# Three-phase graph network forward pass with normalisation, gathers, segment sums and MLPs

A Trainium2 kernel in raw Bass, and a series of changes to it. Each change is traced through the code, then its result is given.

The kernel groups edges by destination tile, scattering them to new slots only when `unsorted` is above zero, then counts node degrees with one-hot matmuls and runs three aggregation phases over the node tiles. In each phase the Pool queue gathers source rows into a 14-slot `ring`, the vector engine builds one-hot matrices in `hot`, and the tensor engine sums the rows of a tile into `p_sum` and multiplies by the layer weights. The scalar engine loads each tile's own row block, moves transposed data out of PSUM, applies activations and stores the next phase's table or the output. The sync engine loads inputs, stages source indices and passes gather completions on through `arrived`. All order between engines, and most order within one, comes from explicit semaphores with counts computed from the phase, tile and group numbers.

## The inputs

The reference program's inputs, by name, type and shape:

~~~text
x: float32 [6250, 256]
src: int32 [100000]
dst: int32 [100000]
L0_gnn_W: float32 [256, 256]
L0_gnn_b: float32 [256]
L1_gnn_W1a: float32 [256, 512]
L1_gnn_b1a: float32 [512]
L1_gnn_W1b: float32 [512, 512]
L1_gnn_b1b: float32 [512]
L1_gnn_W2a: float32 [512, 512]
L1_gnn_b2a: float32 [512]
L1_gnn_W2b: float32 [512, 256]
L1_gnn_b2b: float32 [256]
L1_gnn_eps1: float32 []
L1_gnn_eps2: float32 []
~~~

## The kernel

This version passes the check below.

~~~python
from contextlib import ExitStack
import concourse.bass as bass
from concourse import mybir
F32 = mybir.dt.float32
BF16 = mybir.dt.bfloat16
I32 = mybir.dt.int32
ALU = mybir.AluOpType
ACT = mybir.ActivationFunctionType
AX = mybir.AxisListType
P = 128
LN_EPS = 1e-5
CHUNKS_PER_GROUP = 2
RING = 14
SEGMENT = 7
def gnn_program(nc, x, src, dst, w0, b0, w1a, b1a, w1b, b1b, w2a, b2a, w2b, b2b, eps1, eps2, out):
    nodes, dim = x.shape
    edges = src.shape[0]
    hid = w1a.shape[1]
    tiles = -(-nodes // P)
    full = nodes // P
    last_rows = nodes - full * P
    group_edges = CHUNKS_PER_GROUP * P
    groups = -(-edges // group_edges)
    groups += -groups % RING
    chunks = groups * CHUNKS_PER_GROUP
    slots = chunks * P
    turns = groups // RING
    segments = groups // SEGMENT
    seg_chunks = SEGMENT * CHUNKS_PER_GROUP
    items = groups + tiles - 1
    phase_chunks = items * CHUNKS_PER_GROUP
    kd, kh = dim // P, hid // P
    row_blocks = 7
    block_rows = chunks // row_blocks
    check_rows = 125
    check_cols = edges // check_rows
    sort_unroll = 8
    stat_tiles = 7
    deg_unroll = 8
    assert block_rows <= P and chunks % row_blocks == 0 and check_rows * check_cols == edges
    assert tiles % stat_tiles == 0 and chunks % deg_unroll == 0 and check_cols % sort_unroll == 0
    assert RING == 2 * SEGMENT and hid * 4 == 2048 and CHUNKS_PER_GROUP == 2
    widths = [dim, dim, hid]
    grouped_src = nc.dram_tensor("grouped_src", [slots], I32).ap()
    grouped_dst = nc.dram_tensor("grouped_dst", [slots], I32).ap()
    tables = [nc.dram_tensor(f"table{n}", [tiles * P, w], F32).ap() for n, w in enumerate(widths)]
    ctx = ExitStack()
    with ctx:
        def sb(name, shape, dt=F32):
            return ctx.enter_context(nc.sbuf_tensor(name, shape, dt))
        def ps(name, shape):
            return ctx.enter_context(nc.psum_tensor(name, shape, F32))
        def sem(name):
            return ctx.enter_context(nc.semaphore(name))
        xs = sb("xs", [P, tiles, dim])
        ring = sb("ring", [P, RING, CHUNKS_PER_GROUP, hid])
        first_table = ring[:, :, :, :].rearrange("p a b d -> p (a b d)")[:, 0:tiles * dim] \
            .rearrange("p (t d) -> p t d", d=dim)
        ring_flat = ring[:, :, :, :].rearrange("p a b d -> p (a b d)")
        lent = [0]
        def lend(rows, *free, dt=F32):
            size = 1
            for f in free:
                size *= f
            part = ring_flat[0:rows, lent[0]:lent[0] + size]
            lent[0] += size
            part = part if dt is F32 else part.bitcast(dt)
            if len(free) == 2:
                return part.rearrange("p (a b) -> p a b", a=free[0])
            return part.rearrange("p (a b c) -> p a b c", a=free[0], b=free[1]) if len(free) == 3 else part
        w0_sb = sb("w0_sb", [P, kd, dim])
        w1a_sb = sb("w1a_sb", [P, kd, hid])
        w1b_sb = sb("w1b_sb", [P, kh, hid])
        w2a_sb = sb("w2a_sb", [P, kh, hid])
        w2b_sb = sb("w2b_sb", [P, kh, dim])
        b0_sb = sb("b0_sb", [P, dim])
        b1b_sb = sb("b1b_sb", [P, hid])
        b2b_sb = sb("b2b_sb", [P, dim])
        b1a_sb = sb("b1a_sb", [P, kh])
        b2a_sb = sb("b2a_sb", [P, kh])
        self_scale = sb("self_scale", [P, 3])
        eps_sb = sb("eps_sb", [P, 2])
        ident = sb("ident", [P, P])
        ones = sb("ones", [P, P])
        earlier = sb("earlier", [P, P])
        lane = sb("lane", [P, P])
        lane_bf = sb("lane_bf", [P, P], BF16)
        tile_number = sb("tile_number", [P, tiles])
        tile_base = sb("tile_base", [P, tiles])
        seg_end = sb("seg_end", [1, segments])
        zero_row = sb("zero_row", [1, P + 512], BF16)
        pad_src = sb("pad_src", [1, slots - edges], I32)
        pad_dst = sb("pad_dst", [1, slots - edges], I32)
        rows_i = lend(block_rows, 2, row_blocks, P, dt=I32)
        rows_f = lend(block_rows, 4, row_blocks, P)
        hi_i = lend(block_rows, row_blocks, P, dt=I32)
        lo_i = lend(block_rows, row_blocks, P, dt=I32)
        src_i = sb("src_i", [P, chunks], I32)
        dst_f = sb("dst_f", [P, chunks])
        hi_f = sb("hi_f", [P, chunks])
        lo_f = sb("lo_f", [P, chunks])
        staged_src = sb("staged_src", [P, 2, seg_chunks], I32)
        hi_hot = sb("hi_hot", [P, deg_unroll, tiles], BF16)
        lo_hot = sb("lo_hot", [P, deg_unroll, P], BF16)
        hi_columns = sb("hi_columns", [P, deg_unroll])
        deg = sb("deg", [P, tiles])
        dinv = sb("dinv", [P, tiles])
        deg_root = sb("deg_root", [P, tiles])
        zeros_t = sb("zeros_t", [P, tiles])
        edges_to = sb("edges_to", [P, tiles])
        edges_to_i = sb("edges_to_i", [1, tiles], I32)
        bounds = sb("bounds", [1, tiles + 1], I32)
        bounds_f = sb("bounds_f", [1, tiles])
        ended = sb("ended", [1, segments, tiles - 1])
        ended_n = sb("ended_n", [1, segments])
        free_at = sb("free_at", [1, segments])
        free_at_i = sb("free_at_i", [1, segments], I32)
        stats = sb("stats", [P, tiles, 6])
        moments = sb("moments", [P, tiles, 2])
        var_eps = sb("var_eps", [P, tiles])
        std = sb("std", [P, tiles])
        rstd = sb("rstd", [P, tiles])
        shift = sb("shift", [P, tiles])
        rstd_dinv = sb("rstd_dinv", [P, tiles])
        shift_dinv = sb("shift_dinv", [P, tiles])
        stats1 = sb("stats1", [P, 6])
        moments1 = sb("moments1", [P, 2])
        norm1 = sb("norm1", [P, 4])
        hot = sb("hot", [P, CHUNKS_PER_GROUP, P])
        own = sb("own", [P, hid])
        z = sb("z", [P, hid])
        zT = sb("zT", [P, kh, P])
        aT = sb("aT", [P, kh, P])
        u = sb("u", [P, hid])
        h_again = sb("h_again", [P, dim])
        result = sb("result", [P, hid])
        cur = lend(check_rows, check_cols, dt=I32)
        nxt = lend(check_rows, check_cols, dt=I32)
        sort_a = lend(check_rows, check_cols)
        sort_b = lend(check_rows, check_cols)
        sort_c = lend(check_rows, check_cols)
        sort_d = lend(check_rows, check_cols)
        slot_i = lend(check_rows, check_cols, dt=I32)
        raw_src = lend(check_rows, check_cols, dt=I32)
        falls = sb("falls", [check_rows, 1])
        unsorted = sb("unsorted", [1, 1], I32)
        per_row = sb("per_row", [check_rows, tiles])
        before = sb("before", [check_rows, 3, tiles])
        scatter_in = sb("scatter_in", [check_rows, 3, sort_unroll], I32)
        p_sum = ps("p_sum", [P, 512])
        p_zT = ps("p_zT", [P, 512])
        p_a = ps("p_a", [P, 512])
        p_y = ps("p_y", [P, 512])
        p_turn = ps("p_turn", [P, 2, 512])
        p_deg = ps("p_deg", [P, 512])
        p_misc = ps("p_misc", [P, 512])
        x_loaded = sem("x_loaded")
        weights_loaded = sem("weights_loaded")
        edges_loaded = sem("edges_loaded")
        edges_copied = sem("edges_copied")
        pads_set = sem("pads_set")
        nxt_filled = sem("nxt_filled")
        consts = sem("consts")
        falls_ready = sem("falls_ready")
        falls_total = sem("falls_total")
        flag_ready = sem("flag_ready")
        per_row_ready = sem("per_row_ready")
        before_ready = sem("before_ready")
        slots_ready = sem("slots_ready")
        raw_src_loaded = sem("raw_src_loaded")
        scatter_staged = sem("scatter_staged")
        scattered = sem("scattered")
        edges_grouped = sem("edges_grouped")
        rows_loaded = sem("rows_loaded")
        rows_split = sem("rows_split")
        turned = sem("turned")
        turned_out = sem("turned_out")
        hi_staged = sem("hi_staged")
        hi_ready = sem("hi_ready")
        lo_ready = sem("lo_ready")
        hot_counted = sem("hot_counted")
        deg_summed = sem("deg_summed")
        deg_ready = sem("deg_ready")
        tile_totals = sem("tile_totals")
        bounds_ready = sem("bounds_ready")
        root_ready = sem("root_ready")
        var_ready = sem("var_ready")
        std_ready = sem("std_ready")
        norm_ready = sem("norm_ready")
        table_computed = sem("table_computed")
        table_stored = sem("table_stored")
        staged = [sem(f"staged{n}") for n in range(2)]
        gathered = [sem(f"gathered{n}") for n in range(RING)]
        arrived = sem("arrived")
        hot_ready = sem("hot_ready")
        chunks_summed = sem("chunks_summed")
        sum_ready = sem("sum_ready")
        own_loaded = sem("own_loaded")
        z_ready = sem("z_ready")
        zT_turned = sem("zT_turned")
        zT_ready = sem("zT_ready")
        a_summed = sem("a_summed")
        a_ready = sem("a_ready")
        y_summed = sem("y_summed")
        y_taken = sem("y_taken")
        h_again_ready = sem("h_again_ready")
        x1_ready = sem("x1_ready")
        var1_ready = sem("var1_ready")
        std1_ready = sem("std1_ready")
        norm1_ready = sem("norm1_ready")
        u_ready = sem("u_ready")
        result_ready = sem("result_ready")
        result_stored = sem("result_stored")
        waited = sem("waited")
        sort_steps = sem("sort_steps")
        v_step = sem("v_step")
        block = ctx.enter_context(nc.Block())
        def col(t):
            return bass.ds(t, 1)
        def wait_first(eng, semaphore, value):
            eng.wait_ge(semaphore, value)
            eng.sem_inc(waited, 1)
        def group_range(eng, t):
            first = eng.value_load(bounds[0:1, bass.ds(t, 1)], min_val=0, max_val=groups - 1)
            last = eng.value_load(bounds[0:1, bass.ds(t + 1, 1)], min_val=0, max_val=groups - 1)
            return first, last
        @block.sync
        def _(eng):
            eng.wait_ge(nxt_filled, 1)
            body = (check_rows - 1) * check_cols
            eng.dma_start(cur[:, :], dst.rearrange("(p c) -> p c", p=check_rows)).then_inc(edges_loaded, 16)
            eng.dma_start(nxt[0:check_rows - 1, :], dst[1:1 + body].rearrange("(p c) -> p c", p=check_rows - 1)) \
               .then_inc(edges_loaded, 16)
            eng.dma_start(nxt[check_rows - 1:check_rows, 0:check_cols - 1],
                          dst[1 + body:edges].rearrange("(p c) -> p c", p=1)).then_inc(edges_loaded, 16)
            eng.dma_start(grouped_src[0:edges].rearrange("(p c) -> p c", p=16),
                          src.rearrange("(p c) -> p c", p=16)).then_inc(edges_copied, 16)
            eng.dma_start(grouped_dst[0:edges].rearrange("(p c) -> p c", p=16),
                          dst.rearrange("(p c) -> p c", p=16)).then_inc(edges_copied, 16)
            eng.wait_ge(pads_set, 2)
            eng.dma_start(grouped_src[edges:slots].rearrange("(p c) -> p c", p=1), pad_src[:, :]) \
               .then_inc(edges_copied, 16)
            eng.dma_start(grouped_dst[edges:slots].rearrange("(p c) -> p c", p=1), pad_dst[:, :]) \
               .then_inc(edges_copied, 16)
            eng.dma_start(raw_src[:, :], src.rearrange("(p c) -> p c", p=check_rows)).then_inc(raw_src_loaded, 16)
            eng.wait_ge(edges_copied, 64)
            eng.wait_ge(edges_grouped, 1)
            eng.dma_start(rows_i[:, 0, :, :], grouped_dst.rearrange("(b r c) -> r b c", b=row_blocks, c=P)) \
               .then_inc(rows_loaded, 16)
            eng.dma_start(rows_i[:, 1, :, :], grouped_src.rearrange("(b r c) -> r b c", b=row_blocks, c=P)) \
               .then_inc(rows_loaded, 16)
            for tile, w, k in ((w0_sb, w0, kd), (w1a_sb, w1a, kd), (w1b_sb, w1b, kh), (w2a_sb, w2a, kh),
                               (w2b_sb, w2b, kh)):
                eng.dma_start(tile[:, :, :], w.rearrange("(k p) n -> p k n", p=P)).then_inc(weights_loaded, 16)
            for tile, b in ((b0_sb, b0), (b1b_sb, b1b), (b2b_sb, b2b)):
                eng.dma_start(tile[:, :], b.partition_broadcast(P)).then_inc(weights_loaded, 16)
            for tile, b in ((b1a_sb, b1a), (b2a_sb, b2a)):
                eng.dma_start(tile[:, :], b).then_inc(weights_loaded, 16)
            for n, e in enumerate((eps1, eps2)):
                eng.dma_start(eps_sb[:, n:n + 1], e.partition_broadcast(P)).then_inc(weights_loaded, 16)
            eng.wait_ge(turned_out, 4)
            eng.wait_ge(bounds_ready, 1)
            for ph in range(3):
                def stage(seg, half):
                    eng.dma_start(staged_src[:, half, :], src_i[:, bass.ds(seg * seg_chunks, seg_chunks)]) \
                       .then_inc(staged[half], 16)
                def pass_on(turn, half):
                    for g in range(half * SEGMENT, (half + 1) * SEGMENT):
                        eng.wait_ge(gathered[g], (turn + 1 + turns * ph) * 16 * CHUNKS_PER_GROUP)
                        eng.sem_inc(arrived, 1)
                stage(0, 0)
                stage(1, 1)
                with eng.Fori(0, turns - 1) as turn:
                    for half in range(2):
                        pass_on(turn, half)
                        seg = turn * 2 + half
                        free = eng.value_load(free_at_i[0:1, bass.ds(seg, 1)], min_val=0, max_val=phase_chunks + 2)
                        eng.wait_ge(chunks_summed, free + phase_chunks * ph)
                        stage(seg + 2, half)
                for half in range(2):
                    pass_on(turns - 1, half)
                eng.wait_ge(chunks_summed, 2 + phase_chunks * (ph + 1))
        @block.gpsimd
        def _(eng):
            eng.memset(nxt[:, :], nodes).then_inc(nxt_filled, 1)
            eng.memset(pad_src[:, :], 0).then_inc(pads_set, 1)
            eng.memset(pad_dst[:, :], -1).then_inc(pads_set, 1)
            eng.memset(ones[:, :], 1.0).then_inc(consts, 1)
            eng.iota(lane_bf[:, :], pattern=[[1, P]], base=0, channel_multiplier=0,
                     allow_small_or_imprecise_dtypes=True).then_inc(consts, 1)
            eng.iota(tile_number[:, :], pattern=[[1, tiles]], base=0, channel_multiplier=0,
                     allow_small_or_imprecise_dtypes=True).then_inc(consts, 1)
            eng.wait_ge(consts, 1)
            eng.affine_select(out=ident[:, :], in_=ones[:, :], compare_op=ALU.is_equal, fill=0.0, base=0,
                              pattern=[[-1, P]], channel_multiplier=1).then_inc(consts, 1)
            eng.affine_select(out=earlier[:, :], in_=ones[:, :], compare_op=ALU.is_gt, fill=0.0, base=0,
                              pattern=[[1, P]], channel_multiplier=-1).then_inc(consts, 1)
            eng.iota(lane[:, :], pattern=[[1, P]], base=0, channel_multiplier=0,
                     allow_small_or_imprecise_dtypes=True).then_inc(consts, 1)
            eng.iota(tile_base[:, :], pattern=[[P, tiles]], base=0, channel_multiplier=0,
                     allow_small_or_imprecise_dtypes=True).then_inc(consts, 1)
            eng.iota(seg_end[:, :], pattern=[[SEGMENT, segments]], base=SEGMENT - 1, channel_multiplier=0,
                     allow_small_or_imprecise_dtypes=True).then_inc(consts, 1)
            eng.memset(zero_row[:, :], 0.0).then_inc(consts, 1)
            eng.memset(zeros_t[:, :], 0.0).then_inc(consts, 1)
            eng.wait_ge(flag_ready, 1)
            flag = eng.value_load(unsorted[0:1, 0:1], min_val=0, max_val=edges)
            eng.wait_ge(edges_copied, 64)
            eng.wait_ge(raw_src_loaded, 16)
            with eng.If(flag > 0):
                eng.wait_ge(slots_ready, 1)
                with eng.Fori(0, check_cols // sort_unroll) as n:
                    eng.wait_ge(scattered, n * (32 * sort_unroll))
                    for k, tile in enumerate((slot_i, raw_src, cur)):
                        eng.tensor_copy(scatter_in[:, k, :], tile[:, bass.ds(n * sort_unroll, sort_unroll)]) \
                           .then_inc(scatter_staged, 1)
                    eng.wait_ge(scatter_staged, (n + 1) * 3)
                    eng.sem_inc(waited, 1)
                    for c in range(sort_unroll):
                        for k, table in ((1, grouped_src), (2, grouped_dst)):
                            eng.indirect_dma_start(
                                out=table.rearrange("(n a) -> n a", a=1),
                                out_offset=bass.IndirectOffsetOnAxis(ap=scatter_in[:, 0, c:c + 1], axis=0),
                                in_=scatter_in[:, k, c:c + 1], in_offset=None).then_inc(scattered, 16)
                eng.wait_ge(scattered, check_cols * 32)
                eng.sem_inc(waited, 1)
            eng.sem_inc(edges_grouped, 1)
            eng.wait_ge(turned_out, 2)
            with eng.Fori(0, chunks // deg_unroll) as n:
                wait_first(eng, hi_ready, n * deg_unroll)
                eng.tensor_copy(hi_columns[:, :], hi_f[:, bass.ds(n * deg_unroll, deg_unroll)]) \
                   .then_inc(hi_staged, 1)
                wait_first(eng, hi_staged, n + 1)
                for c in range(deg_unroll):
                    wait_first(eng, hot_counted, n * deg_unroll + c + 1)
                    eng.tensor_scalar(hi_hot[:, c, :], tile_number[:, :], hi_columns[:, c:c + 1], None,
                                      ALU.is_equal).then_inc(hi_ready, 1)
            for ph, width in enumerate(widths):
                if ph == 0:
                    eng.wait_ge(table_stored, 16 * (tiles // stat_tiles))
                else:
                    eng.wait_ge(result_stored, 16 * tiles * ph)
                with eng.Fori(0, turns) as turn:
                    for half in range(2):
                        eng.wait_ge(staged[half], (turn + 1 + turns * ph) * 16)
                        eng.sem_inc(waited, 1)
                        for c in range(seg_chunks):
                            g = half * SEGMENT + c // CHUNKS_PER_GROUP
                            eng.indirect_dma_start(
                                out=ring[:, g, c % CHUNKS_PER_GROUP, 0:width], out_offset=None, in_=tables[ph],
                                in_offset=bass.IndirectOffsetOnAxis(ap=staged_src[:, half, c:c + 1], axis=0)) \
                               .then_inc(gathered[g], 16)
        @block.vector
        def _(eng):
            steps = [0]
            def step(ins):
                steps[0] += 1
                ins.then_inc(v_step, 1)
                eng.wait_ge(v_step, steps[0])
            eng.memset(xs[:, full, :], 0.0).then_inc(x_loaded, 1)
            eng.wait_ge(edges_loaded, 48)
            step(eng.tensor_tensor(sort_a[:, :], nxt[:, :], cur[:, :], ALU.is_lt))
            eng.tensor_reduce(falls[:, :], sort_a[:, :], axis=AX.X, op=ALU.add).then_inc(falls_ready, 1)
            eng.wait_ge(falls_total, 1)
            step(eng.tensor_copy(unsorted[:, :], p_misc[0:1, 0:1]))
            eng.sem_inc(flag_ready, 1)
            flag = eng.value_load(unsorted[0:1, 0:1], min_val=0, max_val=edges)
            with eng.If(flag > 0):
                sorting = [steps[0]]
                def sort_step(ins):
                    sorting[0] += 1
                    ins.then_inc(sort_steps, 1)
                    eng.wait_ge(sort_steps, sorting[0])
                sorting[0] = 0
                sort_step(eng.tensor_scalar(nxt[:, :], cur[:, :], 7, None, ALU.arith_shift_right))
                sort_step(eng.tensor_copy(sort_a[:, :], nxt[:, :]))
                sort_step(eng.memset(sort_d[:, :], 0.0))
                with eng.Fori(0, tiles) as t:
                    eng.tensor_scalar(sort_b[:, :], sort_a[:, :], tile_number[0:check_rows, col(t)], None,
                                      ALU.is_equal).then_inc(sort_steps, 1)
                    eng.wait_ge(sort_steps, t * 2 + (sorting[0] + 1))
                    eng.tensor_reduce(per_row[:, col(t)], sort_b[:, :], axis=AX.X, op=ALU.add) \
                       .then_inc(sort_steps, 1)
                    eng.wait_ge(sort_steps, t * 2 + (sorting[0] + 2))
                sorting[0] += 2 * tiles
                eng.sem_inc(per_row_ready, 1)
                eng.wait_ge(before_ready, 1)
                sort_step(eng.tensor_copy(before[:, 0:2, :].rearrange("p a t -> p (a t)"),
                                          p_misc[0:check_rows, 0:2 * tiles]))
                sort_step(eng.tensor_tensor_scan(before[:, 2, :], before[:, 1, :], zeros_t[0:check_rows, :], 0.0,
                                                 ALU.add, ALU.add))
                sort_step(eng.tensor_sub(before[:, 2, :], before[:, 2, :], before[:, 1, :]))
                sort_step(eng.tensor_add(before[:, 2, :], before[:, 2, :], before[:, 0, :]))
                sort_step(eng.tensor_scalar(before[:, 2, :], before[:, 2, :], -1.0, None, ALU.add))
                with eng.Fori(0, tiles) as t:
                    base = t * 4 + sorting[0]
                    eng.tensor_scalar(sort_b[:, :], sort_a[:, :], tile_number[0:check_rows, col(t)], None,
                                      ALU.is_equal).then_inc(sort_steps, 1)
                    eng.wait_ge(sort_steps, base + 1)
                    eng.tensor_tensor_scan(sort_c[:, :], sort_b[:, :], sort_b[:, :], before[:, 2, col(t)],
                                           ALU.add, ALU.bypass).then_inc(sort_steps, 1)
                    eng.wait_ge(sort_steps, base + 2)
                    eng.tensor_mul(sort_c[:, :], sort_c[:, :], sort_b[:, :]).then_inc(sort_steps, 1)
                    eng.wait_ge(sort_steps, base + 3)
                    eng.tensor_add(sort_d[:, :], sort_d[:, :], sort_c[:, :]).then_inc(sort_steps, 1)
                    eng.wait_ge(sort_steps, base + 4)
                sorting[0] += 4 * tiles
                sort_step(eng.tensor_copy(slot_i[:, :], sort_d[:, :]))
                eng.sem_inc(slots_ready, 1)
            eng.wait_ge(x_loaded, 33)
            for t in range(tiles):
                eng.bn_stats(stats[:, t, :], xs[:, t, :]).then_inc(v_step, 1)
            steps[0] += tiles
            eng.wait_ge(v_step, steps[0])
            for t in range(tiles):
                eng.bn_aggr(moments[:, t, :], stats[:, t, :]).then_inc(v_step, 1)
            steps[0] += tiles
            eng.wait_ge(v_step, steps[0])
            eng.tensor_scalar(var_eps[:, :], moments[:, :, 1], LN_EPS, None, ALU.add).then_inc(var_ready, 1)
            eng.wait_ge(rows_loaded, 32)
            eng.tensor_scalar(hi_i[:, :, :], rows_i[:, 0, :, :], 7, None, ALU.arith_shift_right).then_inc(v_step, 1)
            eng.tensor_scalar(lo_i[:, :, :], rows_i[:, 0, :, :], P - 1, None, ALU.bitwise_and).then_inc(v_step, 1)
            steps[0] += 2
            eng.wait_ge(v_step, steps[0])
            for k, tile in enumerate((hi_i[:, :, :], lo_i[:, :, :], rows_i[:, 0, :, :], rows_i[:, 1, :, :])):
                eng.tensor_copy(rows_f[:, k, :, :], tile).then_inc(rows_split, 1)
            for k, tile in enumerate((hi_f, lo_f, dst_f, src_i)):
                eng.wait_ge(turned, k + 1)
                for bank in range(2):
                    first, last = 4 * bank * block_rows, min(4 * (bank + 1), row_blocks) * block_rows
                    done = eng.tensor_copy(tile[:, first:last], p_turn[:, bank, 0:last - first])
                    done.then_inc(v_step, 1)
                steps[0] += 2
                eng.wait_ge(v_step, steps[0])
                eng.sem_inc(turned_out, 1)
            with eng.Fori(0, chunks // deg_unroll) as n:
                for c in range(deg_unroll):
                    eng.wait_ge(hot_counted, n * deg_unroll + c + 1)
                    eng.tensor_scalar(lo_hot[:, c, :], lane_bf[:, :], lo_f[:, bass.ds(n * deg_unroll + c, 1)],
                                      None, ALU.is_equal).then_inc(lo_ready, 1)
            eng.wait_ge(std_ready, 1)
            step(eng.reciprocal(rstd[:, :], std[:, :]))
            step(eng.scalar_tensor_tensor(shift[:, :], moments[:, :, 0], -1.0, rstd[:, :], ALU.mult, ALU.mult))
            eng.wait_ge(deg_summed, 1)
            eng.tensor_copy(deg[:, :], p_deg[:, 0:tiles]).then_inc(deg_ready, 1)
            eng.wait_ge(root_ready, 1)
            step(eng.reciprocal(dinv[:, :], deg_root[:, :]))
            eng.tensor_mul(rstd_dinv[:, :], rstd[:, :], dinv[:, :]).then_inc(norm_ready, 1)
            eng.tensor_mul(shift_dinv[:, :], shift[:, :], dinv[:, :]).then_inc(norm_ready, 1)
            eng.wait_ge(tile_totals, 1)
            step(eng.tensor_copy(deg[:, :], p_misc[:, 0:tiles]))
            step(eng.tensor_tensor_scan(edges_to[:, :], deg[:, :], zeros_t[:, :], 0.0, ALU.add, ALU.add))
            step(eng.tensor_copy(edges_to_i[:, :], edges_to[0:1, :]))
            step(eng.memset(bounds[:, :], 0))
            step(eng.tensor_scalar(bounds[:, 1:tiles + 1], edges_to_i[:, :], 8, None, ALU.arith_shift_right))
            step(eng.memset(bounds[:, tiles:tiles + 1], groups - 1))
            step(eng.tensor_copy(bounds_f[:, :], bounds[:, 1:tiles + 1]))
            step(eng.tensor_tensor(ended[:, :, :],
                                   bounds_f[:, 0:tiles - 1].unsqueeze(1).to_broadcast([1, segments, tiles - 1]),
                                   seg_end[:, :].unsqueeze(2).to_broadcast([1, segments, tiles - 1]), ALU.is_le))
            step(eng.tensor_reduce(ended_n[:, :], ended[:, :, :], axis=AX.X, op=ALU.add))
            step(eng.tensor_add(free_at[:, :], ended_n[:, :], seg_end[:, :]))
            step(eng.tensor_scalar(free_at_i[:, :], free_at[:, :], float(CHUNKS_PER_GROUP),
                                   float(CHUNKS_PER_GROUP + 2), ALU.mult, ALU.add))
            eng.wait_ge(weights_loaded, 12 * 16)
            step(eng.memset(self_scale[:, 0:1], 1.0))
            step(eng.tensor_scalar(self_scale[:, 1:3], eps_sb[:, :], 1.0, None, ALU.add))
            eng.sem_inc(bounds_ready, 1)
            def one_hots(ph, t):
                first, last = group_range(eng, t)
                with eng.Fori(first, last + 1) as g:
                    for c in range(CHUNKS_PER_GROUP):
                        n = (g + t) * CHUNKS_PER_GROUP + (phase_chunks * ph + c + 1)
                        eng.wait_ge(chunks_summed, n)
                        eng.tensor_scalar(hot[:, c, :], lane[:, :], tile_base[:, col(t)],
                                          dst_f[:, bass.ds(g * CHUNKS_PER_GROUP + c, 1)], ALU.add, ALU.is_equal) \
                           .then_inc(hot_ready, 1)
            def add_own(ph, t):
                n, width = t + tiles * ph, widths[ph]
                eng.wait_ge(sum_ready, n + 1)
                eng.wait_ge(own_loaded, (n + 1) * 16)
                if not (ph == 0 and isinstance(t, int) and t == 0):
                    eng.wait_ge(zT_turned, n)
                eng.scalar_tensor_tensor(z[:, 0:width], own[:, 0:width], self_scale[:, ph:ph + 1],
                                         p_sum[:, 0:width], ALU.mult, ALU.add).then_inc(z_ready, 1)
            def finish_tile(ph, t):
                n = t + tiles * ph
                width = widths[(ph + 1) % 3] if ph < 2 else dim
                eng.wait_ge(y_summed, n + 1)
                if ph == 0:
                    eng.scalar_tensor_tensor(u[:, 0:dim], p_y[:, 0:dim], dinv[:, col(t)], b0_sb[:, :],
                                             ALU.mult, ALU.add).then_inc(y_taken, 1)
                    eng.wait_ge(h_again_ready, t + 1)
                    eng.tensor_add(h_again[:, :], h_again[:, :], xs[:, bass.ds(t, 1), :]
                                   .rearrange("p a d -> p (a d)")).then_inc(x1_ready, 1)
                    eng.wait_ge(y_taken, n + 1)
                    eng.wait_ge(x1_ready, t * 4 + 1)
                    x1 = xs[:, bass.ds(t, 1), :].rearrange("p a d -> p (a d)")
                    eng.scalar_tensor_tensor(x1, u[:, 0:dim], 0.0, h_again[:, :], ALU.max, ALU.add) \
                       .then_inc(x1_ready, 1)
                    wait_first(eng, x1_ready, t * 4 + 2)
                    eng.bn_stats(stats1[:, :], x1).then_inc(x1_ready, 1)
                    wait_first(eng, x1_ready, t * 4 + 3)
                    eng.bn_aggr(moments1[:, :], stats1[:, :]).then_inc(x1_ready, 1)
                    eng.wait_ge(x1_ready, t * 4 + 4)
                    eng.tensor_scalar(norm1[:, 0:1], moments1[:, 1:2], LN_EPS, None, ALU.add) \
                       .then_inc(var1_ready, 1)
                    eng.wait_ge(std1_ready, t + 1)
                    if not (isinstance(t, int) and t == 0):
                        eng.wait_ge(result_ready, n)
                    eng.reciprocal(norm1[:, 2:3], norm1[:, 1:2]).then_inc(norm1_ready, 1)
                    eng.wait_ge(norm1_ready, t * 2 + 1)
                    eng.tensor_scalar(norm1[:, 3:4], moments1[:, 0:1], norm1[:, 2:3], -1.0, ALU.mult, ALU.mult) \
                       .then_inc(norm1_ready, 1)
                elif ph == 1:
                    eng.wait_ge(result_ready, n)
                    eng.tensor_add(u[:, :], p_y[:, :], b1b_sb[:, :]).then_inc(y_taken, 1)
                else:
                    eng.wait_ge(result_ready, n)
                    eng.tensor_add(u[:, 0:dim], p_y[:, 0:dim], b2b_sb[:, :]).then_inc(y_taken, 1)
                    eng.wait_ge(y_taken, n + 1)
                    eng.wait_ge(result_stored, n * 16)
                    eng.tensor_add(result[:, 0:dim], u[:, 0:dim], xs[:, bass.ds(t, 1), :]
                                   .rearrange("p a d -> p (a d)")).then_inc(result_ready, 1)
            for ph in range(3):
                for t in range(2):
                    one_hots(ph, t)
                    add_own(ph, t)
                with eng.Fori(2, tiles) as t:
                    one_hots(ph, t)
                    add_own(ph, t)
                    finish_tile(ph, t - 2)
                finish_tile(ph, tiles - 2)
                finish_tile(ph, tiles - 1)
        @block.tensor
        def _(eng):
            eng.sem_inc(chunks_summed, 2)
            eng.sem_inc(hot_counted, deg_unroll)
            eng.wait_ge(consts, 10)
            eng.wait_ge(falls_ready, 1)
            eng.matmul(p_misc[0:1, 0:2], falls[:, :], ones[0:check_rows, 0:2], start=True, stop=True) \
               .then_inc(falls_total, 1)
            eng.wait_ge(flag_ready, 1)
            flag = eng.value_load(unsorted[0:1, 0:1], min_val=0, max_val=edges)
            with eng.If(flag > 0):
                eng.wait_ge(per_row_ready, 1)
                eng.matmul(p_misc[0:check_rows, 0:tiles], earlier[0:check_rows, 0:check_rows], per_row[:, :],
                           start=True, stop=True)
                eng.matmul(p_misc[0:check_rows, tiles:2 * tiles], ones[0:check_rows, 0:check_rows], per_row[:, :],
                           start=True, stop=True).then_inc(before_ready, 1)
            eng.nop()
            for k in range(4):
                eng.wait_ge(rows_split, k + 1)
                if k:
                    eng.wait_ge(turned_out, k)
                for b in range(row_blocks):
                    done = eng.transpose(p_turn[:, b // 4, (b % 4) * block_rows:(b % 4 + 1) * block_rows],
                                         rows_f[:, k, b, :], ident[0:block_rows, 0:block_rows])
                done.then_inc(turned, 1)
            eng.matmul(p_deg[:, 0:tiles], zero_row[0:1, 0:P], zero_row[0:1, P:P + tiles], start=True, stop=False)
            with eng.Fori(0, chunks // deg_unroll) as n:
                for c in range(deg_unroll):
                    eng.wait_ge(hi_ready, n * deg_unroll + c + 1)
                    eng.wait_ge(lo_ready, n * deg_unroll + c + 1)
                    eng.matmul(p_deg[:, 0:tiles], lo_hot[:, c, :], hi_hot[:, c, :], start=False, stop=False) \
                       .then_inc(hot_counted, 1)
            eng.matmul(p_deg[:, 0:tiles], zero_row[0:1, 0:P], zero_row[0:1, P:P + tiles], start=False, stop=True) \
               .then_inc(deg_summed, 1)
            eng.wait_ge(deg_ready, 1)
            eng.matmul(p_misc[:, 0:tiles], ones[:, :], deg[:, :], start=True, stop=True).then_inc(tile_totals, 1)
            eng.wait_ge(bounds_ready, 1)
            def sum_tile(ph, t):
                n, width = t + tiles * ph, widths[ph]
                first, last = group_range(eng, t)
                if not (ph == 0 and isinstance(t, int) and t == 0):
                    eng.wait_ge(z_ready, n)
                eng.matmul(p_sum[:, 0:width], zero_row[0:1, 0:P], zero_row[0:1, P:P + width], start=True, stop=False)
                with eng.Fori(first, last + 1) as g:
                    eng.wait_ge(arrived, g + (groups * ph + 1))
                    for c in range(CHUNKS_PER_GROUP):
                        eng.wait_ge(hot_ready, (g + t) * CHUNKS_PER_GROUP + (phase_chunks * ph + c + 1))
                        rows = ring[:, bass.ds(g % RING, 1), c, 0:width].rearrange("p a d -> p (a d)")
                        eng.matmul(p_sum[:, 0:width], hot[:, c, :], rows, start=False, stop=False) \
                           .then_inc(chunks_summed, 1)
                eng.matmul(p_sum[:, 0:2], zero_row[0:1, 0:P], zero_row[0:1, P:P + 2], start=False, stop=True) \
                   .then_inc(sum_ready, 1)
            def turn_z(ph, t):
                n = t + tiles * ph
                k = widths[ph] // P
                eng.wait_ge(z_ready, n + 1)
                if not (ph == 0 and isinstance(t, int) and t == 0):
                    eng.wait_ge(zT_ready, n)
                for b in range(k):
                    done = eng.transpose(p_zT[:, b * P:(b + 1) * P], z[:, b * P:(b + 1) * P], ident[:, :])
                done.then_inc(zT_turned, 1)
            def first_product(ph, t):
                n, m = t + tiles * ph, t + tiles * (ph - 1)
                k, w = (kd, w1a_sb) if ph == 1 else (kh, w2a_sb)
                eng.wait_ge(zT_ready, n + 1)
                if not (ph == 1 and isinstance(t, int) and t == 0):
                    eng.wait_ge(a_ready, m)
                for o in range(kh):
                    for i in range(k):
                        done = eng.matmul(p_a[:, o * P:(o + 1) * P], w[:, i, o * P:(o + 1) * P], zT[:, i, :],
                                          start=(i == 0), stop=(i == k - 1))
                done.then_inc(a_summed, 1)
            def second_product(ph, t):
                n, m = t + tiles * ph, t + tiles * (ph - 1)
                k, w, act = ((kd, w0_sb, zT), (kh, w1b_sb, aT), (kh, w2b_sb, aT))[ph]
                width = (dim, hid, dim)[ph]
                if ph == 0:
                    eng.wait_ge(zT_ready, n + 1)
                else:
                    eng.wait_ge(a_ready, m + 1)
                if not (ph == 0 and isinstance(t, int) and t == 0):
                    eng.wait_ge(y_taken, n)
                for i in range(k):
                    done = eng.matmul(p_y[:, 0:width], act[:, i, :], w[:, i, :], start=(i == 0), stop=(i == k - 1))
                done.then_inc(y_summed, 1)
            eng.wait_ge(weights_loaded, 12 * 16)
            for ph in range(3):
                sum_tile(ph, 0)
                turn_z(ph, 0)
                with eng.Fori(1, tiles) as t:
                    sum_tile(ph, t)
                    if ph:
                        first_product(ph, t - 1)
                        turn_z(ph, t)
                        second_product(ph, t - 1)
                    else:
                        second_product(ph, t - 1)
                        turn_z(ph, t)
                if ph:
                    first_product(ph, tiles - 1)
                second_product(ph, tiles - 1)
        @block.scalar
        def _(eng):
            eng.wait_ge(x_loaded, 1)
            eng.dma_start(xs[:, 0:full, :], x[0:full * P, :].rearrange("(t p) d -> p t d", p=P)) \
               .then_inc(x_loaded, 16)
            eng.dma_start(xs[0:last_rows, full, :], x[full * P:nodes, :]).then_inc(x_loaded, 16)
            eng.wait_ge(var_ready, 1)
            eng.activation(std[:, :], var_eps[:, :], ACT.Sqrt).then_inc(std_ready, 1)
            eng.wait_ge(deg_ready, 1)
            eng.wait_ge(consts, 10)
            eng.activation(deg_root[:, :], deg[:, :], ACT.Sqrt, bias=ones[:, 0:1]).then_inc(root_ready, 1)
            eng.wait_ge(norm_ready, 2)
            with eng.Fori(0, tiles // stat_tiles) as n:
                for k in range(stat_tiles):
                    t = n * stat_tiles + k
                    eng.activation(first_table[:, bass.ds(t, 1), :].rearrange("p a d -> p (a d)"),
                                   xs[:, bass.ds(t, 1), :].rearrange("p a d -> p (a d)"), ACT.Relu,
                                   bias=shift_dinv[:, col(t)], scale=rstd_dinv[:, col(t)]) \
                       .then_inc(table_computed, 1)
                eng.wait_ge(table_computed, (n + 1) * stat_tiles)
                eng.dma_start(tables[0].rearrange("(t p) d -> p t d", p=P)[:, bass.ds(n * stat_tiles, stat_tiles), :],
                              first_table[:, bass.ds(n * stat_tiles, stat_tiles), :]).then_inc(table_stored, 16)
            eng.wait_ge(table_stored, 16 * (tiles // stat_tiles))
            def load_own(ph, t):
                n, width = t + tiles * ph, widths[ph]
                if not (ph == 0 and isinstance(t, int) and t == 0):
                    eng.wait_ge(z_ready, n)
                eng.dma_start(own[:, 0:width], tables[ph][bass.ds(t * P, P), :]).then_inc(own_loaded, 16)
            def copy_zT(ph, t):
                n = t + tiles * ph
                k = widths[ph] // P
                eng.wait_ge(zT_turned, n + 1)
                if not (ph == 0 and isinstance(t, int) and t == 0):
                    if ph == 0 or (ph == 1 and isinstance(t, int) and t == 0):
                        eng.wait_ge(y_summed, n)
                    else:
                        eng.wait_ge(a_summed, n - tiles)
                eng.activation(zT[:, 0:k, :].rearrange("p k n -> p (k n)"), p_zT[:, 0:k * P], ACT.Copy) \
                   .then_inc(zT_ready, 1)
            def hidden(ph, t):
                n, m = t + tiles * ph, t + tiles * (ph - 1)
                bias = b1a_sb if ph == 1 else b2a_sb
                eng.wait_ge(a_summed, m + 1)
                if not (ph == 1 and isinstance(t, int) and t == 0):
                    eng.wait_ge(y_summed, n)
                for o in range(kh):
                    done = eng.activation(aT[:, o, :], p_a[:, o * P:(o + 1) * P], ACT.Relu, bias=bias[:, o:o + 1])
                done.then_inc(a_ready, 1)
            def h_again_of(t):
                if not (isinstance(t, int) and t == 0):
                    wait_first(eng, x1_ready, t * 4)
                eng.activation(h_again[:, :], xs[:, bass.ds(t, 1), :].rearrange("p a d -> p (a d)"), ACT.Relu,
                               bias=shift[:, col(t)], scale=rstd[:, col(t)]).then_inc(h_again_ready, 1)
            def finish_tile(ph, t):
                n = t + tiles * ph
                if ph == 0:
                    eng.wait_ge(var1_ready, t + 1)
                    eng.activation(norm1[:, 1:2], norm1[:, 0:1], ACT.Sqrt).then_inc(std1_ready, 1)
                    eng.wait_ge(norm1_ready, t * 2 + 2)
                    if not (isinstance(t, int) and t == 0):
                        eng.wait_ge(result_stored, n * 16)
                    eng.sem_inc(waited, 1)
                    eng.activation(result[:, 0:dim], xs[:, bass.ds(t, 1), :].rearrange("p a d -> p (a d)"),
                                   ACT.Relu, bias=norm1[:, 3:4], scale=norm1[:, 2:3]).then_inc(result_ready, 1)
                    width = dim
                elif ph == 1:
                    eng.wait_ge(y_taken, n + 1)
                    eng.wait_ge(result_stored, n * 16)
                    eng.activation(result[:, :], u[:, :], ACT.Relu).then_inc(result_ready, 1)
                    width = hid
                eng.wait_ge(result_ready, n + 1)
                if ph < 2:
                    eng.dma_start(tables[ph + 1][bass.ds(t * P, P), :], result[:, 0:width]) \
                       .then_inc(result_stored, 16)
                elif isinstance(t, int) and t == full:
                    eng.dma_start(out[full * P:nodes, :], result[0:last_rows, 0:dim]).then_inc(result_stored, 16)
                else:
                    eng.dma_start(out[bass.ds(t * P, P), :], result[:, 0:dim]).then_inc(result_stored, 16)
            eng.wait_ge(weights_loaded, 12 * 16)
            for ph in range(3):
                if ph:
                    eng.wait_ge(result_stored, 16 * tiles * ph)
                load_own(ph, 0)
                copy_zT(ph, 0)
                load_own(ph, 1)
                if ph:
                    hidden(ph, 0)
                copy_zT(ph, 1)
                with eng.Fori(2, tiles) as t:
                    load_own(ph, t)
                    if ph == 0:
                        h_again_of(t - 2)
                    else:
                        hidden(ph, t - 1)
                    copy_zT(ph, t)
                    finish_tile(ph, t - 2)
                if ph:
                    hidden(ph, tiles - 1)
                for t in (tiles - 2, tiles - 1):
                    if ph == 0:
                        h_again_of(t)
                    finish_tile(ph, t)
            eng.wait_ge(result_stored, 16 * tiles * 3)
_INS = ["x", "src", "dst", "L0_gnn_W", "L0_gnn_b", "L1_gnn_W1a", "L1_gnn_b1a", "L1_gnn_W1b", "L1_gnn_b1b",
        "L1_gnn_W2a", "L1_gnn_b2a", "L1_gnn_W2b", "L1_gnn_b2b", "L1_gnn_eps1", "L1_gnn_eps2"]
_BY_PARTITION = ["L1_gnn_b1a", "L1_gnn_b2a"]
def kernel(**inputs):
    import numpy as np
    import concourse.bacc as bacc
    from concourse.bass_utils import run_bass_kernel_spmd
    nc = bacc.Bacc("TRN2", target_bir_lowering=False, num_devices=1)
    arrays, args = {}, []
    for name in _INS:
        a = np.ascontiguousarray(inputs[name])
        if a.ndim == 0:
            a = a.reshape(1)
        if name in _BY_PARTITION:
            a = np.ascontiguousarray(a.reshape(-1, P).T)
        arrays[f"in_{name}"] = a
        args.append(nc.dram_tensor(f"in_{name}", a.shape, mybir.dt.from_np(a.dtype), kind="ExternalInput").ap())
    shape = arrays["in_x"].shape
    out = nc.dram_tensor("out", shape, F32, kind="ExternalOutput").ap()
    gnn_program(nc, *args, out)
    r = run_bass_kernel_spmd(nc, [arrays], core_ids=[0])
    return r.results[0]["out"]
~~~

## The check

Each version is built for the chip and then run in the instruction-level simulator with its race detector on. The run must end, and the outputs must be finite and agree with the reference within bounds. A version can fail by a data race (a PSUM bank conflict among them), a semaphore race, a deadlock, NaN or inf, wrong values, a read of memory that it has not written, or a refusal by the build. The simulator fills memory that was never written with NaN and refuses most reads of bytes that still belong to an earlier tile.

## Change 1, to the kernel above

~~~diff
--- before.py
+++ after.py
@@ -322,8 +322,7 @@
                                 out=table.rearrange("(n a) -> n a", a=1),
                                 out_offset=bass.IndirectOffsetOnAxis(ap=scatter_in[:, 0, c:c + 1], axis=0),
                                 in_=scatter_in[:, k, c:c + 1], in_offset=None).then_inc(scattered, 16)
-                eng.wait_ge(scattered, check_cols * 32)
-                eng.sem_inc(waited, 1)
+                    wait_first(eng, scattered, (n + 1) * (32 * sort_unroll))
             eng.sem_inc(edges_grouped, 1)
             eng.wait_ge(turned_out, 2)
             with eng.Fori(0, chunks // deg_unroll) as n:
~~~

The change moves the full wait on `scattered` from after the scatter loop to the end of each pass, where it becomes a `wait_first` with a per-pass count. Two things are to be checked: whether `edges_grouped` is raised only after every indirect DMA into `grouped_src` and `grouped_dst` has landed, and whether each count waited on `scattered` equals what the passes so far have issued.

`wait_first(eng, scattered, (n + 1) * (32 * sort_unroll))` stands one level outside `for c in range(sort_unroll)`, so it is the last line of each pass. The loop makes `check_cols // sort_unroll` passes, and `check_cols % sort_unroll == 0` is asserted. In the last pass the wait therefore asks for `check_cols * 32`, the same total that the line after the loop asked for. `eng.sem_inc(edges_grouped, 1)` follows on the same queue, so it is raised only after every scatter has landed.

One pass issues 8 columns times 2 tables, which is 16 indirect DMAs, and each adds 16 to `scattered`. That is 256 per pass, equal to `32 * sort_unroll`. At the end of pass n exactly (n + 1) * 256 has been issued and no transfer of a later pass is in flight, so no later increment can stand in for a missing one. The Trainium skill's page "DMA: Bandwidth & Descriptors" states that only the full count means the data has landed. The remaining wait at the head, n * 256, is then already met, and `scatter_in` is free for its next copies.

Verdict: it passes the check.

Result: the version passed the check.

## Change 2, on top of change 1

~~~diff
--- before.py
+++ after.py
@@ -310,7 +310,6 @@
             with eng.If(flag > 0):
                 eng.wait_ge(slots_ready, 1)
                 with eng.Fori(0, check_cols // sort_unroll) as n:
-                    eng.wait_ge(scattered, n * (32 * sort_unroll))
                     for k, tile in enumerate((slot_i, raw_src, cur)):
                         eng.tensor_copy(scatter_in[:, k, :], tile[:, bass.ds(n * sort_unroll, sort_unroll)]) \
                            .then_inc(scatter_staged, 1)
@@ -326,7 +325,6 @@
             eng.sem_inc(edges_grouped, 1)
             eng.wait_ge(turned_out, 2)
             with eng.Fori(0, chunks // deg_unroll) as n:
-                wait_first(eng, hi_ready, n * deg_unroll)
                 eng.tensor_copy(hi_columns[:, :], hi_f[:, bass.ds(n * deg_unroll, deg_unroll)]) \
                    .then_inc(hi_staged, 1)
                 wait_first(eng, hi_staged, n + 1)
@@ -522,10 +520,11 @@
                     eng.tensor_add(result[:, 0:dim], u[:, 0:dim], xs[:, bass.ds(t, 1), :]
                                    .rearrange("p a d -> p (a d)")).then_inc(result_ready, 1)
             for ph in range(3):
-                for t in range(2):
+                for t in range(3):
                     one_hots(ph, t)
                     add_own(ph, t)
-                with eng.Fori(2, tiles) as t:
+                finish_tile(ph, 0)
+                with eng.Fori(3, tiles) as t:
                     one_hots(ph, t)
                     add_own(ph, t)
                     finish_tile(ph, t - 2)
@@ -618,9 +617,7 @@
                 done.then_inc(y_summed, 1)
             eng.wait_ge(weights_loaded, 12 * 16)
             for ph in range(3):
-                sum_tile(ph, 0)
-                turn_z(ph, 0)
-                with eng.Fori(1, tiles) as t:
+                def tile_step(t):
                     sum_tile(ph, t)
                     if ph:
                         first_product(ph, t - 1)
@@ -629,6 +626,11 @@
                     else:
                         second_product(ph, t - 1)
                         turn_z(ph, t)
+                sum_tile(ph, 0)
+                turn_z(ph, 0)
+                tile_step(1)
+                with eng.Fori(2, tiles) as t:
+                    tile_step(t)
                 if ph:
                     first_product(ph, tiles - 1)
                 second_product(ph, tiles - 1)
@@ -720,7 +722,7 @@
                 if ph:
                     hidden(ph, 0)
                 copy_zT(ph, 1)
-                with eng.Fori(2, tiles) as t:
+                def tile_step(t):
                     load_own(ph, t)
                     if ph == 0:
                         h_again_of(t - 2)
@@ -728,6 +730,9 @@
                         hidden(ph, t - 1)
                     copy_zT(ph, t)
                     finish_tile(ph, t - 2)
+                tile_step(2)
+                with eng.Fori(3, tiles) as t:
+                    tile_step(t)
                 if ph:
                     hidden(ph, tiles - 1)
                 for t in (tiles - 2, tiles - 1):
~~~

The change removes the waits that open each pass of the scatter loop and of the `hi_hot` loop, and peels one more tile out of the vector, tensor and scalar tile loops. Two things are to be checked: whether `hi_columns` is rewritten only after every `tensor_scalar` of the previous pass has read it, and whether the peeled tiles keep every semaphore count and wait of the loop form.

`hi_columns` is written by one Pool `tensor_copy` per pass and read by eight `tensor_scalar` calls, each raising `hi_ready`. Two kinds of wait remain for Pool in the pass. Of pass n, `hi_staged` at n + 1 covers only the copy. `hot_counted` starts at 8 through `eng.sem_inc(hot_counted, deg_unroll)` and gains one per matmul, so the last wait, for 8n + 8, asks for 8n matmuls, which consumed one-hots of passes before n. In pass 0 it asks for none. The copy of pass n + 1 thus overwrites columns whose reads in pass n no wait covers.

The peeled calls keep the loop's sequence. In them an integer tile 0 omits only waits whose count is zero, such as `a_ready` at m = 0 and `result_stored` at n = 0. The scatter pass still ends by waiting for (n + 1) * 256.

By the Trainium skill's "GPSIMD Engine Reference" each Q7 core finishes its share before its next instruction, and both lines use the same partitions, so a chip would keep these reads. The detector requires semaphore order, and the write to `hi_columns` races.

Verdict: it fails with a data race.

Result: the version failed with a data race.

~~~text
RaceCondition: Single-core race (core 0)
WRITE(hi_columns) without proper synchronization with prior op READ(hi_columns) which is Pool instruction #20, but this WRITE is only synchronized with Pool instructions through #19.
Prior Instruction I-597 :  PL TensorScalarPtr out=[dt.bfloat16@hi_hot_set:[[392, 128], [1, 49]]] in=[dt.float32@tile_number_set:[[49, 128], [1, 49]], dt.float32@hi_columns_set:[[8, 128], [1, 1]]] op0=AluOpType.is_equal reverse0=False op1=AluOpType.bypass reverse1=False apply_transpose=False is_tensor_scalar_addr=False is_scalar_tensor_tensor=False is_tensor_tensor_scan=False negate_second_output=False  update:S[hi_ready]++1
Current Instruction I-582 :  PL TensorCopy out=[dt.float32@hi_columns_set:[[8, 128], [1, 8]]] in=[dt.float32@hi_f_set:R[Pool_tmp_587][[784, 128], [1, 8]]]  update:S[hi_staged]++1
~~~

## Change 3, to the kernel above

~~~diff
--- before.py
+++ after.py
@@ -327,7 +327,6 @@
             eng.sem_inc(edges_grouped, 1)
             eng.wait_ge(turned_out, 2)
             with eng.Fori(0, chunks // deg_unroll) as n:
-                wait_first(eng, hi_ready, n * deg_unroll)
                 eng.tensor_copy(hi_columns[:, :], hi_f[:, bass.ds(n * deg_unroll, deg_unroll)]) \
                    .then_inc(hi_staged, 1)
                 wait_first(eng, hi_staged, n + 1)
~~~

The change removes the `wait_first` on `hi_ready` that precedes the copy into `hi_columns` in each pass of the `hi_hot` loop. Two things are to be checked: whether each slot of `hi_hot` is rewritten only after the matmul that reads it has raised `hot_counted`, and whether `hi_columns` is rewritten only after every `tensor_scalar` of the previous pass has read it.

Each `tensor_scalar` into `hi_hot[:, c, :]` follows `wait_first(eng, hot_counted, n * deg_unroll + c + 1)`. The tensor engine raises `hot_counted` by 8 at its start and by one per matmul. A value of 8n + c + 1 therefore means 8(n - 1) + c + 1 finished matmuls, the last being the one that read slot `c` in pass n - 1. The slots of `hi_hot` remain guarded.

`hi_columns` has a single buffer. The copy of pass n fills its eight columns and eight `tensor_scalar` calls read them, one column each. Ahead of the next copy the queue has passed `hi_staged` at n + 1, which covers the earlier copy, and `hot_counted` at 8n + 8, which stands for 8n matmuls and so only for reads in passes before n. In pass 0 the starting 8 meets it with no matmul at all. No wait covers the reads of pass n.

The Trainium skill's "GPSIMD Engine Reference" has each Q7 core finish its share before the next instruction, and the partitions match, so a chip would keep the values. The race detector needs a semaphore order, and the copy into `hi_columns` has none.

Verdict: it fails with a data race.

Result: the version failed with a data race.

~~~text
RaceCondition: Single-core race (core 0)
WRITE(hi_columns) without proper synchronization with prior op READ(hi_columns) which is Pool instruction #20, but this WRITE is only synchronized with Pool instructions through #19.
Prior Instruction I-598 :  PL TensorScalarPtr out=[dt.bfloat16@hi_hot_set:[[392, 128], [1, 49]]] in=[dt.float32@tile_number_set:[[49, 128], [1, 49]], dt.float32@hi_columns_set:[[8, 128], [1, 1]]] op0=AluOpType.is_equal reverse0=False op1=AluOpType.bypass reverse1=False apply_transpose=False is_tensor_scalar_addr=False is_scalar_tensor_tensor=False is_tensor_tensor_scan=False negate_second_output=False  update:S[hi_ready]++1
Current Instruction I-583 :  PL TensorCopy out=[dt.float32@hi_columns_set:[[8, 128], [1, 8]]] in=[dt.float32@hi_f_set:R[Pool_tmp_588][[784, 128], [1, 8]]]  update:S[hi_staged]++1
~~~
